# A change to a kernel

A Trainium2 kernel in raw Bass. Each change is traced through the code before it is run; then its result is given, and at the end why.

## The inputs

The reference program's inputs, by name, type and shape:

~~~text
L0_attn_x: float32 [16, 512, 256]
L0_attn_w_qkv: float32 [768, 256]
L0_attn_b_qkv: float32 [768]
L0_attn_w_proj: float32 [256, 256]
L0_attn_b_proj: float32 [256]
L0_attn_pos_independent: float32 [64, 2]
L0_ffn_kernel: bfloat16 [256, 256]
L0_ffn_input_scale: float32 [1]
L0_ffn_kernel_scale: float32 [1]
L0_ffn_bias: bfloat16 [256]
~~~

## The kernel

This version passes the check below. Parts that the changes do not touch are left out, as marked.

~~~python
import itertools
from contextlib import ExitStack
import numpy as np
import concourse.bass as bass
from concourse import mybir
P = 128
B, T, C = 16, 512, 256
H, HD = 16, 16
TT = T // P
CT = C // P
G = 4
HU = H // G
BASE = 2500
EPS = 1e-5
PAIRS = H // 2
ROWS = 4
SLOTS = 12
CHUNKS = 12
ROW = G * SLOTS
WJ = [T - P * j for j in range(TT)]
LAST_SLOT = [3, 7, 11]
QUERY_TILES = [(3,)] * 4 + [(2,)] * 4 + [(1, 0)] * 4
PV_AT = [(1, 0), (2, 3), (3, 3), (0, 0)]
PV_REST_AT = {0: (1, 3), 3: (0, 3)}
MT_AT, FIRST_MT_AT = [(0, 3), (1, 3), (2, 3), (3, 3)], (0, 2)
QK_AT = [(0, 6), (0, 9), (1, 6), (1, 9)]
V_AT = [(2, 6), (2, 9)]
FF_AT = [(2, 0), (2, 0)]
PJ_AT = [(3, 0), (3, 6)]
T_AT = (3, 9)
OUT_AT = 4
FIRST_MT_OUT_AT = (0, 3)
MAX_AT, FIRST_MAX_AT = 2, (0, 1)
QK_HI_AT, QK_LO_AT = [(0, 6), (0, 9), (1, 6), (1, 9)], [(0, 7), (0, 10), (1, 7), (1, 10)]
V_OUT_AT = [(2, 6), (2, 9)]
AH_AT = [(2, 2), (2, 3)]
FF_OUT_AT = [(2, 0), (2, 1)]
RESULT_AT = [(3, 0), (3, 6)]
NORM_AT = [(3, 1), (3, 3), (3, 4), (3, 6)]
XH_AT = [(3, 9), (3, 10)]
XL_AT = [(3, 9), (0, 2)]
INVERT_AT, LAST_INVERT_AT = (0, 8), (2, 11)
LATE_INVERT_AT, LATE_AH_AT = (1, 1), [(2, 4), (2, 5)]
LAST_DENOMINATORS_AT, LAST_INVERSES_AT = (3, 7), (3, 9)
STATS_AT, AGGR_AT = [(0, 6), (0, 6), (1, 3), (1, 3)], (1, 6)
MAGIC_AT, FIRST_MAGIC_AT = [(2, 1), (2, 2), (2, 3)], [(0, 1), (0, 3), (0, 4)]
FIRST_CHUNKS = [0, 1, 4, 5, 8, 9, 2, 3, 6, 7, 10, 11]
KINDS = ("PV", "MT", "QK", "V", "FF", "PJ", "T")
ORDER = [(KINDS[kind], i) for _, kind, i in sorted((at, kind, i) for kind, ats in enumerate(
    (PV_AT, MT_AT, QK_AT, V_AT, FF_AT, PJ_AT, [T_AT, T_AT])) for i, at in enumerate(ats))]
assert len(ORDER) % 2 == 0
MISC_BANK = {job: n % 2 for n, job in enumerate(ORDER)}
MISC_BANK["V", 0], MISC_BANK["V", 1] = MISC_BANK["V", 1], MISC_BANK["V", 0]
MASKED = -1.0e30
LEAST = -3.0e38
Q_HI, K_HI = slice(0, 2), slice(0, 3, 2)
Q_LO, K_LO = 2, 1
E4_LEAST = 2.0 ** -6
E4_MAGIC = 1.5 * 2.0 ** 20
E4_OVER = float(np.finfo(np.float32).max / np.float32(464.0))
F32 = mybir.dt.float32
F32R = mybir.dt.float32r
BF16 = mybir.dt.bfloat16
I32 = mybir.dt.int32
ALU = mybir.AluOpType
ACT = mybir.ActivationFunctionType
AX_X = mybir.AxisListType.X
AX_XY = mybir.AxisListType.XY
def due(jobs, g, k, lag=0):
    return [i for i, (jg, jk) in enumerate(jobs) if SLOTS * jg + jk == SLOTS * g + k - lag]
def position_tables():
    dim = C // 2
    freqs = (1.0 / BASE ** (np.arange(dim, dtype=np.float64) / dim))[: dim - C // 4].astype(np.float32)
    angle = np.arange(T, dtype=np.float64)[None, :] * freqs.astype(np.float64)[:, None]
    c, s = np.cos(angle).reshape(8, 8, T), np.sin(angle).reshape(8, 8, T)
    q = np.concatenate([c, s], axis=1).reshape(P, T)
    k = np.concatenate([c - s, c + s], axis=1).reshape(P, T)
    return [a.reshape(4, 32, T).swapaxes(0, 1).reshape(P, T).astype(np.float32) for a in (q, k)]
def build(nc, x, w_qkv, b_qkv, w_proj, b_proj, pos, ffn_w, s_in, s_k, ffn_b, feat_q, feat_k, out):
    with ExitStack() as ctx:
        def sb(name, shape, dt):
            return ctx.enter_context(nc.sbuf_tensor(name, shape, dt))
        def ps(name, shape):
            return ctx.enter_context(nc.psum_tensor(name, shape, F32))
        def sem(name):
            return ctx.enter_context(nc.semaphore(name))
        STK = sb("stacks", [P, PAIRS, 2, T], F32R)
        EXT = sb("low_features", [P, PAIRS // 2, 2, T], F32R)
        PROBS = sb("probs", [P, HU * (T + sum(WJ))], F32)
        X = sb("x_ring", [P, 4, TT, C], F32)
        XN = sb("xn", [P, TT, C], F32)
        XH = sb("xnT_hi", [P, CT, T], F32R)
        XL = sb("xnT_lo", [P, CT, T], F32R)
        QKP = sb("qk_parts", [P, 2, ROWS, 2, T], F32R)
        VA = sb("v_ones", [P, TT, H, HD, 2], F32)
        VS = sb("v_rows", [P, TT, C], F32)
        OT = sb("out_T", [P, T], F32)
        AS = sb("attn", [P, 2, CT, T], F32)
        DEN = sb("denominators", [P, T // 8], F32)
        RT = sb("last_inverses_T", [P, 2, TT * HU], F32)
        RTX = sb("last_inverses_T_wide", [P, 2, TT * HU, HD], F32)
        RDEN = sb("denominators_inv", [P, T // 8], F32)
        AH = sb("attn_hi", [P, CT, T], F32R)
        AL = sb("attn_lo", [P, CT, T], F32R)
        XB = sb("xnT_bf16", [P, CT, T], BF16)
        QZ = sb("quant_work", [P, 2, CT, T], F32)
        QT, QM = QZ[:, 0], QZ[:, 1]
        QE = XN[:, :, :].rearrange("p t c -> p (t c)").rearrange("p (a n) -> p a n", n=T)
        XQ = sb("xq", [P, CT, T], BF16)
        Y1 = XB[:, :, :].rearrange("p a n -> p (a n)").rearrange("p (t c) -> p t c", c=C)
        MX = sb("row_max", [P, 2, HU * 2 * TT], F32)
        MH = sb("row_max_hi", [P, 2, HU * 2 * TT], F32R)
        SGN = sb("part_sign", [HU * 2 * TT, 2], F32)
        MTS = sb("neg_max_T", [HU * 2 * TT, 2, P], F32R)
        ST6 = sb("bn_six", [P, TT, 6], F32)
        MV = sb("mean_var", [P, TT, 2], F32)
        VE = sb("var_eps", [P, TT], F32)
        RSTD = sb("rstd", [P, TT], F32)
        NH = sb("neg_half", [P, TT], F32)
        NM = sb("neg_mean", [P, TT], F32)
        NMR = sb("neg_mean_rstd", [P, TT], F32)
        WH = sb("w_qkvT_hi", [P, CT, 3 * C], F32R)
        WL = sb("w_qkvT_lo", [P, CT, 3 * C], F32R)
        PH = sb("w_projT_hi", [P, CT, C], F32R)
        PL = sb("w_projT_lo", [P, CT, C], F32R)
        KQ = sb("ffn_w_q", [P, CT, C], BF16)
        IDF = sb("ident_f32", [P, P], F32)
        NID = sb("neg_ident", [P, P], F32R)
        CMQ = sb("causal_mask_q", [P, T], BF16)
        BQ = sb("b_qkv", [P, 6], F32)
        BP = sb("b_proj", [P, C], F32)
        BF = sb("b_ffn", [P, C], BF16)
        SC = sb("ffn_scales", [P, 5], F32)
        POS = sb("pos_col", [P, 1], F32)
        HEAD = sb("same_head", [P, P], F32)
        ROWC = sb("rows_of_head", [P, 4], F32)
        CSUM = sb("const_bias", [P, 2], F32)
        CPART = sb("const_bias_parts", [P, 5, 2], F32)
        CLO = sb("const_bias_hi", [P, 2], F32R)
        RB = QE
# ... lines 141 to 148 left out
        SB_ = [ps(f"score_{i}", [P, 512]) for i in "abc"]
        STB = [ps(f"scoreT_{i}", [P, 512]) for i in "abc"]
        MBS = [ps("misc_a", [P, 512]), ps("misc_b", [P, 512])]
        w_loaded = sem("qk_weights_loaded")
        wv_loaded = sem("v_weights_loaded")
        bq_loaded = sem("qk_bias_loaded")
        bq_scaled = sem("q_bias_scaled")
        bp_ready = sem("v_bias_projected")
        bp_made = sem("biases_added")
        first_pair = sem("first_pair_loaded")
        sign_step = sem("part_sign_steps")
        rows_made = sem("head_rows_made")
        head_made = sem("same_head_steps")
        csum_ready = sem("const_bias_in_psum")
        csum_copied = sem("const_bias_copied")
        cpart_step = sem("const_bias_steps")
        const_made = sem("const_rows_made")
        small_loaded = sem("small_inputs_loaded")
        consts_made = sem("constants_made")
        ident_steps = sem("identity_steps")
        feat_raw = sem("features_loaded_raw")
        setup_T = sem("setup_transposed")
        setup_hi = sem("setup_hi_written")
        setup_lo = sem("setup_lo_written")
        setup_step = sem("setup_vector_steps")
        feat_hi = sem("feature_hi_written")
        feat_parts = sem("feature_parts_made")
        feat_loaded = [sem(f"low_features{g}_loaded") for g in range(2)]
        kq_step = sem("ffn_weight_steps")
        kq_made = sem("ffn_weights_quantised")
        x_loaded = sem("x_loaded")
        bn_done = sem("bn_stats_done")
        mv_done = sem("mean_var_done")
        ve_done = sem("var_eps_done")
        nm_done = sem("neg_mean_done")
        rstd_done = sem("rstd_done")
        nmr_done = sem("neg_mean_rstd_done")
        xn_ready = sem("xn_ready")
        t_ready = sem("xnT_in_psum")
        xb_ready = sem("xnT_bf16_written")
        xh_ready = sem("xnT_hi_written")
        xl_ready = sem("xnT_lo_written")
        qk_ready = sem("qk_in_psum")
        qh_ready = sem("qk_hi_written")
        qc_ready = sem("first_qk_hi_copied")
        ql_ready = sem("qk_lo_written")
        stack_loaded = [sem(f"stack{g}_loaded") for g in range(G)]
        max_loaded = [sem(f"max{g}_in_stack") for g in range(G)]
        s_ready = sem("scores_in_psum")
        max_done = sem("chunk_max_done")
        mh_done = sem("max_hi_written")
        mt_ready = sem("max_T_in_psum")
        mts_ready = sem("max_T_written")
        st_ready = sem("scoresT_in_psum")
        exp_done = sem("exp_done")
        mask_done = sem("probs_masked")
        pv_done = sem("pv_done")
        ot_ready = sem("out_T_written")
        ot_stored = [sem(f"out_T{i}_regrouped") for i in range(2)]
        den_loaded = [sem(f"denominators{i}_regrouped") for i in range(2)]
        rc_ready = sem("denominators_inverted")
        rc_stored = sem("inverses_stored")
        rb_loaded = sem("inverses_spread")
        lt_ready = sem("last_denominators_transposed")
        li_ready = sem("last_denominators_inverted")
        lw_ready = sem("last_inverses_widened")
        ly_ready = sem("last_inverses_in_psum")
        la_ready = sem("last_heads_in_psum")
        lc_ready = sem("last_heads_copied")
        lp_done = sem("last_first_half_projected")
        div_done = sem("attn_divided")
        ah_ready = sem("attn_hi_written")
        al_ready = sem("attn_lo_written")
        v_ready = sem("v_in_psum")
        vs_ready = sem("v_rows_written")
        va_ready = sem("v_beside_ones")
        qt_done = sem("quant_t_done")
        qz_done = sem("quant_over_done")
        qk_magic = sem("quant_guard_done")
        qe_done = sem("quant_exponent_done")
        qm_done = sem("quant_magic_done")
        qr_done = sem("quant_rounded")
        xq_ready = sem("xq_ready")
        ff_ready = sem("ffn_in_psum")
        y1_ready = sem("y1_written")
        y2_ready = sem("y2_written")
        xp_ready = sem("x_plus_bias")
# ... lines 236 to 239 left out
        def probs(g, j):
            if j == 0:
                o, w, at = HU * T * (g % 2), T, slice(0, T)
            elif j == 1:
                o, w, at = 2 * HU * T, WJ[1], slice(0, WJ[1])
            else:
                o, w, at = 2 * HU * T + HU * WJ[1], WJ[2] + WJ[3], slice(0, WJ[2]) if j == 2 else slice(WJ[2], WJ[2] + WJ[3])
            return PROBS[:, o:o + HU * w].rearrange("p (h n) -> p h n", h=HU)[:, :, at]
        def by_pairs(a):
            return a.rearrange("p (i j) -> p j i", j=4)
        def pair_rows(u):
            return slice(u % 4, P, 4)
        def head_rows(h):
            return slice(64 * (h % 2) + h // 2, 64 * (h % 2) + 64, 4)
        def qk_part(m, part):
            at = ((Q_HI, Q_LO), (K_HI, K_LO))[m % 2][part]
            return QKP[:, m // 2, at, m % 2, :]
        def misc_of(kind, i):
            return MBS[MISC_BANK[kind, i]]
        def probs_slot(g, k):
            if k < 8:
                return probs(g, k // 4)[:, k % 4, :]
            o = 2 * HU * T + HU * WJ[1] + (WJ[2] + WJ[3]) * (k % 4)
            return PROBS[:, o:o + WJ[2] + WJ[3]]
        def rows_of(h):
            return slice(64 * (h % 2), 64 * (h % 2) + 64), h // 2
        def max_rows(g, h):
            o, u = 64 * (h % 2), (HU * g + h) // 2
            if g < 2:
                return EXT[o + 32:o + 34, u, 0, :].bitcast(F32)
            return STK[o + 11:o + 16:4, u, 0, :].bitcast(F32)
        def send_max(eng, g, heads=range(HU)):
            for h in heads:
                eng.dma_start(max_rows(g, h), MTS[2 * TT * h:2 * TT * h + 2 * TT, g % 2, :].bitcast(F32)) \
                    .then_inc(max_loaded[g], 16)
        def wait_alone(eng, always, *pairs):
            held = [(s, v if isinstance(v, int) else eng.compute_val(v)) for s, v in pairs]
            eng.wait_ge(*always)
            for s, v in held:
                eng.wait_ge(s, v)
        def send_attn(eng, b, g):
            r = 64 * (g % 2)
            eng.dma_start(attn_row(b)[r:r + HU * HD, g // 2, :], OT[0:P:2, :]).then_inc(ot_stored[g % 2], 16)
            eng.dma_start(DEN[32 * g:32 * g + 32, :], OT[1:P:2 * HD, :]).then_inc(den_loaded[g % 2], 16)
        def store_last(eng, t):
            eng.wait_ge(out_ready, 2 * B + t + 1)
            eng.dma_start(out[B - 1:B, P * t:P * t + P, :].rearrange("o p c -> p (o c)"), x_slot(B - 1)[:, t, :]) \
                .then_inc(out_stored, 16)
        recips = nc.dram_tensor("recips", (H, T), F32, kind="Internal").ap()
        def attn_row(b):
            return AS[:, bass.ds(b % 2, 1), :, :].rearrange("p o a n -> p (o a) n")
        def x_slot(b):
            return X[:, bass.ds(b % 4, 1), :, :].rearrange("p o t c -> p (o t) c")
        block = ctx.enter_context(nc.Block())
        @block.sync
        def _(sp):
            def load_x(b):
                sp.dma_start(x_slot(b), x[bass.ds(b, 1), :, :].rearrange("o (t p) c -> p (o t) c", p=P)) \
                    .then_inc(x_loaded, 16)
            def load_stack(b, g):
                for u in (2 * g, 2 * g + 1):
                    sp.dma_start(STK[:, u, :, :].bitcast(F32), QKP[pair_rows(u), u // 4, :, :, :].bitcast(F32)) \
                        .then_inc(stack_loaded[g], 16)
            def load_max(b, g):
                sp.wait_ge(mts_ready, 4 * b + g + 1)
                send_max(sp, g)
            def regroup(b, g, early):
                if g == 0 and not early:
                    wait_alone(sp, (w_loaded, 16), (al_ready, b), (rc_ready, b), (ot_ready, 4 * b + g + 1))
                else:
                    sp.wait_ge(ot_ready, 4 * b + g + 1)
                send_attn(sp, b, g)
            def store_recips(b):
                wait_alone(sp, (w_loaded, 16), (rc_ready, b + 1), (rb_loaded, 32 * (b + 1)))
                sp.dma_start(recips.rearrange("h (e j) -> (h e) j", e=8), RDEN[:, :]).then_inc(rc_stored, 16)
            def spread_recips(b, last):
                if not last:
                    wait_alone(sp, (w_loaded, 16), (rc_stored, 16 * (b + 1)), (t_ready, 2 * (b + 3)))
                else:
                    sp.wait_ge(rc_stored, 16 * (b + 1))
                    sp.wait_ge(qm_done, 2 * B)
                for ct in range(CT):
                    src = recips[8 * ct:8 * ct + 8, :].unsqueeze(1).broadcast_to([8, HD, T])
                    sp.dma_start(RB[:, ct, :], src).then_inc(rb_loaded, 16)
            def first_heads_recips():
                sp.wait_ge(rc_ready, B)
                sp.wait_ge(rb_loaded, 32 * B)
                sp.dma_start(recips[0:8, :].rearrange("h (e j) -> (h e) j", e=8), RDEN[0:64, :]).then_inc(rc_stored, 16)
                sp.wait_ge(rc_stored, 16 * B)
                sp.wait_ge(div_done, B - 1)
                sp.dma_start(RB[:, 0, :], recips[0:8, :].unsqueeze(1).broadcast_to([8, HD, T])).then_inc(rb_loaded, 16)
            sp.sem_inc(out_stored, 16)
            sp.sem_inc(rb_loaded, 32)
            sp.sem_inc(stack_loaded[0], 16)
            load_x(0)
            sp.dma_start(w_raw[:, 0:4, :], w_qkv[0:2 * C, :].rearrange("(m p) c -> p m c", p=P)).then_inc(w_loaded, 16)
            sp.dma_start(w_raw[:, 4:6, :], w_qkv[2 * C:3 * C, :].rearrange("(m p) c -> p m c", p=P)) \
                .then_inc(wv_loaded, 16)
            sp.dma_start(BQ[:, 4:6], b_qkv[2 * C:3 * C].rearrange("(m p) -> p m", p=P),
                         allow_slow_non_contiguous=True).then_inc(small_loaded, 16)
            sp.dma_start(SC[:, 0:1], s_in.partition_broadcast(P)).then_inc(small_loaded, 16)
# ... lines 341 to 347 left out
            def load_low_features(g):
                for h in range(HU * g, HU * g + HU):
                    o = 64 * (h % 2)
                    sp.dma_start(EXT[o:o + 32, h // 2, :, :].bitcast(F32),
                                 ext_raw[head_rows(h), :, :, :].bitcast(F32)).then_inc(feat_loaded[g], 16)
            sp.wait_ge(feat_parts, 1)
            sp.wait_ge(consts_made, 3)
            load_low_features(0)
            sp.wait_ge(ql_ready, 2)
            sp.wait_ge(qc_ready, 2)
            for u, loaded in enumerate((first_pair, stack_loaded[0])):
                sp.dma_start(STK[:, u, :, :].bitcast(F32), QKP[pair_rows(u), 0, :, :, :].bitcast(F32)).then_inc(loaded, 16)
            load_stack(0, 1)
            sp.wait_ge(ql_ready, 4)
            sp.wait_ge(qc_ready, 4)
            sp.wait_ge(const_made, 2)
            load_low_features(1)
            sp.wait_ge(mts_ready, 1)
            send_max(sp, 0, (0, 1))
            load_stack(0, 2)
            def store_out(b):
                sp.wait_ge(out_ready, 2 * (b + 1))
                sp.dma_start(out[bass.ds(b - 1, 1), :, :].rearrange("o (t p) c -> p (o t) c", p=P),
                             x_slot(b + 3)).then_inc(out_stored, 16)
            def body(b, first, last, load):
                if not first:
                    sp.wait_ge(st_ready, ROW * b)
                load_stack(b, 3)
                if load:
                    if not first:
                        sp.wait_ge(out_stored, 16 * b)
                    sp.wait_ge(x_loaded, 16 * (b + 2))
                    load_x(b + 2)
                if last:
                    load_max(b, 1)
                if not first:
                    regroup(b - 1, 3, False)
                if not last:
                    load_max(b, 1)
                if not first:
                    store_recips(b - 1)
                if not last:
                    wait_alone(sp, (w_loaded, 16), (st_ready, ROW * b + SLOTS),
                               (ql_ready, 4 * (b + 1) + 2))
                    load_stack(b + 1, 0)
                if not first:
                    spread_recips(b - 1, last)
                load_max(b, 2)
                regroup(b, 0, first)
                if not last:
                    wait_alone(sp, (w_loaded, 16), (st_ready, ROW * b + 2 * SLOTS))
                    load_stack(b + 1, 1)
                load_max(b, 3)
                regroup(b, 1, first)
                if last:
                    first_heads_recips()
                if not last:
                    wait_alone(sp, (w_loaded, 16), (st_ready, ROW * b + 3 * SLOTS),
                               (ql_ready, 4 * (b + 1) + 4))
                    load_stack(b + 1, 2)
                if not last:
                    load_max(b + 1, 0)
                regroup(b, 2, first)
                if not first and not last:
                    store_out(b)
            body(0, True, False, True)
            with sp.Fori(1, B - 2) as b:
                body(b, False, False, True)
            body(B - 2, False, False, False)
            body(B - 1, False, True, False)
            store_out(B - 1)
            for t in (0, 2):
                store_last(sp, t)
            sp.wait_ge(out_stored, 16 * (B + 4))
        @block.tensor
        def _(pe):
            mm = nc.tensor.matmul
            bank_read = [None, None]
            def done(kind, i, b):
                return {"V": (vs_ready, 2 * b + i + 3), "T": (xl_ready, 2 * b + i + 5),
                        "QK": (ql_ready, 4 * b + i + 5), "FF": (y1_ready, 2 * b + i + 1),
                        "PV": (ot_ready, 4 * b + (i + 1) % G), "PJ": (out_ready, 2 * b + i + 1), "MT": (mts_ready, 4 * b + i + 2)}[kind]
            def misc(kind, i, b):
                n = MISC_BANK[kind, i]
                if bank_read[n]:
                    pe.wait_ge(*bank_read[n])
                bank_read[n] = done(kind, i, b)
                return MBS[n]
            def split3(o, a, b_, n):
                (ah, al), (bh, bl) = a, b_
                for ct in range(CT):
                    for i, (l, r) in enumerate(((ah, bh), (ah, bl), (al, bh))):
                        last = mm(o, l(ct), r(ct), start=(ct == 0 and i == 0), stop=(ct == CT - 1 and i == 2))
                return last
            def job_T(b, ct):
                if ct == 0:
                    pe.wait_ge(xn_ready, TT * (b + 1))
                bank = misc("T", ct, b - 2)
                for t in range(TT):
                    last = nc.tensor.transpose(bank[:, P * t:P * t + P], XN[:, t, P * ct:P * ct + P], IDF[:, :])
                last.then_inc(t_ready, 1)
            def job_QK(b, m):
                col = P * [0, 2, 1, 3][m]
                if m == 0:
                    pe.wait_ge(xl_ready, 2 * (b + 1))
                bank = misc("QK", m, b - 1)
                split3(bank[:, :], (lambda ct: WH[:, ct, col:col + P], lambda ct: WL[:, ct, col:col + P]),
                       (lambda ct: XH[:, ct, :], lambda ct: XL[:, ct, :]), T).then_inc(qk_ready, 1)
            def by_tokens(bank, i, ah, al, bh, bl):
                for t in (2 * i, 2 * i + 1):
                    o = bank[:, C * (t % 2):C * (t % 2) + C]
                    last = split3(o, (lambda ct: ah[:, ct, P * t:P * t + P], lambda ct: al[:, ct, P * t:P * t + P]),
                                  (bh, bl), C)
                return last
            def job_V(b, i):
                by_tokens(misc("V", i, b - 1), i, XH, XL, lambda ct: WH[:, ct, 2 * C:3 * C], lambda ct: WL[:, ct, 2 * C:3 * C]) \
                    .then_inc(v_ready, 1)
            def job_PJ(b, i):
                if i == 0:
                    pe.wait_ge(al_ready, b + 2)
                by_tokens(misc("PJ", i, b + 1), i, AH, AL, lambda ct: PH[:, ct, :], lambda ct: PL[:, ct, :]).then_inc(pj_ready, 1)
            def job_FF(b, i):
                if i == 0:
                    pe.wait_ge(xq_ready, b + 1)
                    pe.wait_ge(kq_made, 1)
                bank = misc("FF", i, b)
                for t in (2 * i, 2 * i + 1):
                    for ct in range(CT):
                        last = mm(bank[:, C * (t % 2):C * (t % 2) + C], XQ[:, ct, P * t:P * t + P], KQ[:, ct, :],
                                  start=(ct == 0), stop=(ct == CT - 1))
                last.then_inc(ff_ready, 1)
            def job_MT(b, g):
                pe.wait_ge(mh_done, 4 * b + g + 1)
                bank = misc("MT", (g - 1) % G, b if g else b - 1)
                mm(bank[0:HU * 2 * TT, 0:P], MX[:, g % 2, :], IDF[:, :], start=True, stop=False, is_transpose=True)
                mm(bank[0:HU * 2 * TT, 0:P], MH[:, g % 2, :], NID[:, :], start=False, stop=True).then_inc(mt_ready, 1)
            def scores(b, g, c, n=None):
                early = n is not None
                n = CHUNKS * g + c if n is None else n
                rows, u = rows_of(HU * g + (c % 4 ^ 1))
                if c == 0 and not early:
                    pe.wait_ge(stack_loaded[g], 32 * (b + 1))
                if n >= 3 or not early:
                    pe.wait_ge(max_done, ROW * b + n - 2)
                o = 0
                for qt in QUERY_TILES[c]:
                    w = P * (qt + 1)
                    last = mm(SB_[n % 3][:, o:o + w], STK[rows, u, 0, P * qt:P * qt + P], STK[rows, u, 1, 0:w],
                              start=True, stop=True)
                    o += w
                    if qt == QUERY_TILES[c][-1]:
                        last.then_inc(s_ready, 1)
                    yield
            def scores_T(b, g, k, first):
                n = SLOTS * g + k
                rows, u = rows_of(HU * g + k % 4)
                if k == 0:
                    if isinstance(b, int) and b == 0 and g < 2:
                        pe.wait_ge(feat_loaded[g], 64)
                    pe.wait_ge(max_loaded[g], 64 * (b + 1))
                if n >= 3 or not first:
                    pe.wait_ge(exp_done, ROW * b + n - 2)
                tiles = [k // 4] if k < 8 else [2, 3]
                o = 0
                for j in tiles:
                    bank = STB[n % 3][:, o:o + WJ[j]]
                    o += WJ[j]
                    last = mm(bank, STK[rows, u, 1, P * j:P * j + P], STK[rows, u, 0, P * j:T], start=True, stop=(g >= 2))
                    if g < 2:
# ... lines 517 to 522 left out
            def in_turn(*streams):
                streams = list(streams)
                while streams:
                    streams = [x for x in streams if next(x, streams) is not streams]
            def pv(b, g, tiles, then):
# ... lines 528 to 531 left out
                elif then and g < 3:
                    job_MT(*then)
                bank = misc_of("PV", g)
                for j in tiles:
                    pe.wait_ge(mask_done, 12 * b + 3 * g + min(j, 2) + 1)
# ... lines 537 to 547 left out
            def warm(n, bank):
                for _ in range(n):
                    mm(bank[:, :], CMQ[:, 0:P], CMQ[:, :], start=True, stop=True)
            pe.wait_ge(ident_steps, 5)
            warm(8, SB_[0])
            pe.wait_ge(w_loaded, 16)
            for ct in range(CT):
                for m in range(4):
# ... lines 556 to 566 left out
            pe.wait_ge(feat_raw, 48)
            mm(STB[1][:, 0:2], HEAD[:, :], POS[:, 0:1].broadcast_to([P, 2]), start=True, stop=True).then_inc(csum_ready, 1)
            warm(8, STB[2])
            pe.wait_ge(setup_lo, 2)
# ... lines 571 to 584 left out
            def project_bias():
                pe.wait_ge(setup_lo, 4)
                pe.wait_ge(bq_scaled, 1)
                for ct in range(CT):
                    for i, w in enumerate((PH, PL)):
                        last = mm(STB[0][:, 0:C], BQ[:, 4 + ct:5 + ct].broadcast_to([P, P]), w[:, ct, :].bitcast(F32),
                                  start=(ct == 0 and i == 0), stop=(ct == CT - 1 and i == 1))
                last.then_inc(bp_ready, 1)
            def warm_halves(n):
                for _ in range(n):
                    for half, bank in ((slice(0, 64), STB[2]), (slice(64, P), STB[1])):
                        mm(bank[:, :], STK[half, 0, 1, 0:P], STK[half, 0, 0, :], start=True, stop=True)
            job_V(0, 1)
            pe.wait_ge(first_pair, 16)
            for n, c in enumerate(FIRST_CHUNKS):
                if n == CHUNKS // 2:
                    pe.wait_ge(stack_loaded[0], 32)
# ... lines 602 to 626 left out
            def last_denominators(g):
                pe.wait_ge(ot_ready, 4 * (B - 1) + g + 1)
                for t in range(TT):
                    o = HU * (TT * (g - 2) + t)
                    last = mm(SB_[2][:, o:o + HU], OT[:, P * t:P * t + P], IDF[:, 1:P:2 * HD], start=True, stop=True)
                last.then_inc(lt_ready, 1)
            def last_inverses(g):
                r = 64 * (g % 2)
                pe.wait_ge(lw_ready, g - 1)
                for t in range(TT):
                    last = mm(SB_[0][r:r + 64, P * t:P * t + P], RTX[:, g - 2, HU * t:HU * t + HU, :].rearrange("p h d -> p (h d)"),
                              IDF[:, :], start=True, stop=True)
                last.then_inc(ly_ready, 1)
            def body(b, first, last, more):
                if not first and not last:
                    for n in range(2):
                        job = [x for x in ORDER if MISC_BANK[x] == n][-1]
                        bank_read[n] = done(*job, b - 1)
                for g in range(G):
                    nb, ng = (b, g + 2) if g < 2 else (b + 1, g - 2)
                    ahead = not (last and g >= 2)
                    for k in range(SLOTS):
                        pb, pg = (b, g - 1) if g else (b - 1, 3)
                        if ahead:
                            in_turn(scores_T(b, g, k, first), scores(nb, ng, k))
                        else:
                            in_turn(scores_T(b, g, k, first))
                        if not (first and g == 0):
                            then = None if last and g in (0, 3) else (b, g + 1) if g < 3 else (b + 1, 0)
                            if (g, k) == PV_AT[pg]:
                                pv(pb, pg, range(1) if pg in PV_REST_AT else range(TT), None if pg in PV_REST_AT else then)
                            if pg in PV_REST_AT and (g, k) == PV_REST_AT[pg]:
                                pv(pb, pg, range(1, TT), then)
                        if (first or last) and (g, k) == FIRST_MT_AT:
                            job_MT(b, 1)
                        if last and (g, k) == LAST_DENOMINATORS_AT:
                            pe.wait_ge(max_done, ROW * B)
                            last_denominators(2)
                        if last and (g, k) == LAST_INVERSES_AT:
                            last_inverses(2)
                        if not last:
                            for i in due(QK_AT, g, k):
                                job_QK(b + 1, i)
                            for i in due(V_AT, g, k):
                                job_V(b + 1, i)
                        for i in due(FF_AT, g, k):
                            job_FF(b, i)
                        if not first:
                            for i in due(PJ_AT, g, k):
                                job_PJ(b - 1, i)
                        if (g, k) == T_AT and more:
                            for i in range(CT):
                                job_T(b + 2, i)
            body(0, True, False, True)
            with pe.Fori(1, B - 2) as b:
                body(b, False, False, True)
            body(B - 2, False, False, False)
            body(B - 1, False, True, False)
            pv(B - 1, 3, range(TT), None)
            banks = STB + [MBS[1 - MISC_BANK["PV", 3]]]
            everything, first_half, last_half = (slice(0, P), 0), (slice(0, 64), 1), (slice(64, P), 1)
            def last_PJ(part, a, w, start=False, stop=False, signal=None):
                rows, ct = part
                for t in range(TT):
                    last = mm(banks[t][:, 0:C], a[rows, ct, P * t:P * t + P], w[rows, ct, :], start=start, stop=stop)
                    if signal is not None:
                        last.then_inc(signal, 1)
            pe.wait_ge(exp_done, ROW * B)
            pe.wait_ge(out_ready, 2 * B)
            pe.wait_ge(ah_ready, 2 * B - 1)
            last_PJ(everything, AH, PH, start=True)
            last_PJ(everything, AH, PL)
            last_denominators(3)
            mm(SB_[1][64:P, :], IDF[:, 0:P:2], OT[:, :], start=True, stop=True).then_inc(la_ready, 1)
            pe.wait_ge(al_ready, B + 1)
            last_PJ(everything, AL, PH)
            last_inverses(3)
            pe.wait_ge(ah_ready, 2 * B)
            last_PJ(first_half, AH, PH)
            last_PJ(first_half, AH, PL)
            pe.wait_ge(al_ready, B + 2)
            last_PJ(first_half, AL, PH, signal=lp_done)
            pe.wait_ge(lp_done, TT)
            pe.wait_ge(ah_ready, 2 * B + 1)
            last_PJ(last_half, AH, PH)
            last_PJ(last_half, AH, PL)
            pe.wait_ge(al_ready, B + 3)
            last_PJ(last_half, AL, PH, stop=True, signal=pj_ready)
        @block.scalar
        def _(act):
            A = nc.scalar.activation
            act.dma_start(fq_raw, feat_q).then_inc(feat_raw, 16)
            act.dma_start(fk_raw, feat_k).then_inc(feat_raw, 16)
            act.dma_start(POS[:, :], pos.rearrange("a b -> (a b)").rearrange("(p o) -> p o", o=1)) \
                .then_inc(feat_raw, 16)
            for m in range(4):
                act.dma_start(BQ[:, m:m + 1], b_qkv[P * m:P * m + P].rearrange("(j i) -> i j", j=4),
                              allow_slow_non_contiguous=True).then_inc(bq_loaded, 16)
            def V_evac(b, i, n=None):
                act.wait_ge(v_ready, 2 * b + (i if n is None else n) + 1)
                if i == 0 and not (isinstance(b, int) and b == 0):
                    act.wait_ge(va_ready, b)
                A(VS[:, 2 * i:2 * i + 2, :], misc_of("V", i)[:, :].rearrange("p (t c) -> p t c", c=C), ACT.Copy).then_inc(vs_ready, 1)
            def XH_evac(b, ct):
                act.wait_ge(t_ready, 2 * b + ct + 1)
                A(XH[:, ct, :], misc_of("T", ct)[:, :], ACT.Copy).then_inc(xh_ready, 1)
            def XB_evac(b, ct):
                A(XB[:, ct, :], misc_of("T", ct)[:, :], ACT.Copy).then_inc(xb_ready, 1)
            def QK_evac(b, m):
                act.wait_ge(qk_ready, 4 * b + m + 1)
                for g in ((0, 1) if m < 2 else (2, 3)):
                    act.wait_ge(stack_loaded[g], 32 * b)
                bias = [0, 2, 1, 3][m]
                A(qk_part(m, 0), misc_of("QK", m)[:, :].unsqueeze(1).broadcast_to([P, 2, T]), ACT.Identity, bias=BQ[:, bias:bias + 1]).then_inc(qh_ready, 1)
            def max_hi(b, g):
                act.wait_ge(max_done, ROW * b + CHUNKS * (g + 1))
                whole = MX[:, g % 2, :].rearrange("p (h i t) -> p h i t", i=2, t=TT)[:, :, 1, :]
                both = MH[:, g % 2, :].rearrange("p (h i t) -> p i h t", i=2, t=TT)
                A(both, whole.unsqueeze(1).broadcast_to([P, 2, HU, TT]), ACT.Copy).then_inc(mh_done, 1)
            def max_T(b, g):
                if isinstance(b, int) and b == 0 and g == 0:
                    act.wait_ge(sign_step, 2)
                act.wait_ge(mt_ready, 4 * b + g + 1)
                A(MTS[:, g % 2, :], misc_of("MT", (g - 1) % G)[0:HU * 2 * TT, 0:P], ACT.Copy, scale=SGN[:, 1:2]) \
                    .then_inc(mts_ready, 1)
            def normalise(b, t):
                if t == 0:
                    act.wait_ge(t_ready, 2 * b)
                    if not (isinstance(b, int) and b == 1):
                        act.wait_ge(qm_done, 2 * b)
                wait_alone(act, (w_loaded, 16), (nmr_done, b + 1))
                A(XN[:, t, :], x_slot(b)[:, t, :], ACT.Identity, scale=RSTD[:, t:t + 1], bias=NMR[:, t:t + 1]) \
                    .then_inc(xn_ready, 1)
            for ct in range(CT):
                act.wait_ge(setup_T, ct + 1)
                A(WH[:, ct, 0:C], SB_[ct][:, 0:C], ACT.Copy, scale=HD ** -0.5)
                A(WH[:, ct, C:2 * C], SB_[ct][:, C:2 * C], ACT.Copy).then_inc(setup_hi, 1)
            act.wait_ge(bq_loaded, 64)
            A(BQ[:, 0:2], BQ[:, 0:2], ACT.Copy, scale=HD ** -0.5).then_inc(bq_scaled, 1)
            act.wait_ge(nmr_done, 1)
            for t in range(TT):
                A(XN[:, t, :], x_slot(0)[:, t, :], ACT.Identity, scale=RSTD[:, t:t + 1], bias=NMR[:, t:t + 1]) \
                    .then_inc(xn_ready, 1)
            for ct in range(CT):
                XH_evac(0, ct)
            act.wait_ge(csum_ready, 1)
            A(CSUM[:, :], STB[1][:, 0:2], ACT.Copy).then_inc(csum_copied, 1)
            for ct in range(CT):
                act.wait_ge(xl_ready, ct + 1)
                XB_evac(0, ct)
            act.wait_ge(bq_scaled, 1)
            def first_QK_evac(m):
                act.wait_ge(qk_ready, m + 1)
                bias = [0, 2, 1, 3][m]
                A(qk_part(m, 0)[:, 0, :], misc_of("QK", m)[:, :], ACT.Identity, bias=BQ[:, bias:bias + 1]).then_inc(qh_ready, 1)
                act.wait_ge(qh_ready, m + 1)
                A(qk_part(m, 0)[:, 1, :], qk_part(m, 0)[:, 0, :].bitcast(F32), ACT.Copy).then_inc(qc_ready, 1)
            for m in (0, 1):
                first_QK_evac(m)
            act.wait_ge(setup_T, 3)
            A(WH[:, :, 2 * C:3 * C], SB_[2][:, :].rearrange("p (a c) -> p a c", c=C), ACT.Copy).then_inc(setup_hi, 1)
            for m in (2, 3):
                first_QK_evac(m)
            for t in range(TT):
                normalise(1, t)
            for n, i in enumerate((1, 0)):
                V_evac(0, i, n)
            max_hi(0, 0)
# ... lines 795 to 797 left out
            act.wait_ge(setup_T, 4)
            A(PH[:, :, :], STB[0][:, :].rearrange("p (a c) -> p a c", c=C), ACT.Copy).then_inc(setup_hi, 1)
            act.wait_ge(qz_done, 1)
            for ct in range(CT):
# ... lines 802 to 804 left out
            def out_T(b, g, skip_wait):
                act.wait_ge(pv_done, 4 * b + g + 1)
                if not skip_wait:
                    before = (g - 1) % 2, 16 * (2 * b + (g + 1) // 2)
                    act.wait_ge(ot_stored[before[0]], before[1])
                    act.wait_ge(den_loaded[before[0]], before[1])
                if g == 3 and isinstance(b, int) and b == B - 1:
                    act.wait_ge(lt_ready, 1)
                A(OT[:, :], misc_of("PV", g)[:, :], ACT.Copy).then_inc(ot_ready, 1)
            def attn_hi(b, ct):
                if ct == 0:
                    act.wait_ge(div_done, b + 1)
                    act.wait_ge(pj_ready, 2 * (b + 1))
                A(AH[:, ct, :], attn_row(b)[:, ct, :], ACT.Copy).then_inc(ah_ready, 1)
            def body(b, first, last, more):
                for g in range(G):
                    for k in range(SLOTS):
# ... lines 822 to 840 left out
                        if not last:
                            for i in due(QK_HI_AT, g, k):
                                QK_evac(b + 1, i)
                            for i in due(V_OUT_AT, g, k):
# ... lines 845 to 856 left out
                        for i in due(FF_OUT_AT, g, k):
                            act.wait_ge(ff_ready, 2 * b + i + 1)
                            if i == 0 and not last:
                                act.wait_ge(qz_done, b + 2)
                            A(Y1[:, 2 * i:2 * i + 2, :], misc_of("FF", i)[:, :].rearrange("p (t c) -> p t c", c=C),
                              ACT.Identity, scale=SC[:, 3:4]).then_inc(y1_ready, 1)
            body(0, True, False, True)
            with act.Fori(1, B - 2) as b:
# ... lines 865 to 868 left out
            def last_hi(n, rows, ct):
                act.wait_ge(div_done, B + n)
                A(AH[rows, ct, :], last_attn[rows, ct, :], ACT.Copy).then_inc(ah_ready, 1)
            act.wait_ge(pj_ready, 2 * B)
            last_hi(0, slice(0, P), 0)
            last_hi(1, slice(0, 64), 1)
            out_T(B - 1, 3, False)
            act.wait_ge(la_ready, 1)
            A(last_attn[64:P, 1, :], SB_[1][64:P, :], ACT.Copy).then_inc(lc_ready, 1)
            last_hi(2, slice(64, P), 1)
            for t in (1, 3):
                store_last(act, t)
        @block.vector
        def _(dve):
            V = nc.vector
            def stats(b, t):
                if t == 0:
                    dve.wait_ge(x_loaded, 16 * (b + 1))
                V.bn_stats(ST6[:, t, :], x_slot(b)[:, t, :]).then_inc(bn_done, 1)
            def aggregate(b):
                if not (isinstance(b, int) and b == 0):
                    dve.wait_ge(ve_done, b)
                    dve.wait_ge(nm_done, b)
                for t in range(TT):
                    wait_alone(dve, (x_loaded, 16), (bn_done, 4 * b + t + 1))
                    V.bn_aggr(MV[:, t, :], ST6[:, t, :]).then_inc(mv_done, 1)
            def T_lo(b, ct):
                if isinstance(b, int) and b == 0:
                    dve.wait_ge(xh_ready, ct + 1)
                else:
                    dve.wait_ge(xb_ready, 2 * b + ct + 1)
                V.tensor_tensor(XL[:, ct, :], misc_of("T", ct)[:, :], XH[:, ct, :].bitcast(F32), ALU.subtract) \
                    .then_inc(xl_ready, 1)
            def QK_lo(b, m):
                bias = [0, 2, 1, 3][m]
                dve.wait_ge(qh_ready, 4 * b + m + 1)
                V.scalar_tensor_tensor(out=qk_part(m, 1), in0=misc_of("QK", m)[:, :], scalar=BQ[:, bias:bias + 1],
                                       in1=qk_part(m, 0)[:, 0, :].bitcast(F32), op0=ALU.add, op1=ALU.subtract) \
                    .then_inc(ql_ready, 1)
            def chunk_max(b, g, c, n=None):
                n, h, o = CHUNKS * g + c if n is None else n, c % 4 ^ 1, 0
                wait_alone(dve, (x_loaded, 16), (s_ready, ROW * b + n + 1))
                for qt in QUERY_TILES[c]:
                    w = P * (qt + 1)
                    bank = SB_[n % 3][:, o:o + w]
                    o += w
                    last = V.tensor_tensor_reduce(bank, bank, CMQ[:, T - w:T], 1.0, LEAST, ALU.add, ALU.max,
                                                  MX[:, g % 2, 8 * h + 4 + qt:8 * h + 5 + qt])
                last.then_inc(max_done, 1)
            def invert(b):
                for i in range(2):
                    dve.wait_ge(den_loaded[i], 32 * (b + 1))
                V.reciprocal(RDEN[:, :], DEN[:, :]).then_inc(rc_ready, 1)
            def result(b, i):
                dve.wait_ge(pj_ready, 2 * b + i + 3)
                dve.wait_ge(xy_ready, b + 1)
                xs = x_slot(b + 4)[:, 2 * i:2 * i + 2, :]
                V.tensor_tensor(xs, misc_of("PJ", i)[:, :].rearrange("p (t c) -> p t c", c=C), xs, ALU.add) \
                    .then_inc(out_ready, 1)
            def quant_magic(b, part):
# ... lines 929 to 942 left out
            def then(ins):
                step[0] += 1
                ins.then_inc(setup_step, 1)
                dve.wait_ge(setup_step, step[0])
# ... lines 947 to 991 left out
            dve.wait_ge(consts_made, 1)
            for n, c in enumerate(FIRST_CHUNKS):
                chunk_max(0, 0, c, n)
            dve.wait_ge(kq_step, 3)
# ... lines 996 to 1010 left out
            def invert_last(g):
                dve.wait_ge(lt_ready, g - 1)
                o = HU * TT * (g - 2)
                V.reciprocal(RT[:, g - 2, :], SB_[2][:, o:o + HU * TT]).then_inc(li_ready, 1)
                dve.wait_ge(li_ready, g - 1)
                V.tensor_copy(RTX[:, g - 2, :, :], RT[:, g - 2, :].unsqueeze(2).broadcast_to([P, TT * HU, HD])).then_inc(lw_ready, 1)
            def body(b, first, last, more):
                for g in range(G):
                    nb, ng = (b, g + 2) if g < 2 else (b + 1, g - 2)
                    ahead = not (last and g >= 2)
                    for k in range(SLOTS):
                        if ahead:
                            chunk_max(nb, ng, k)
                        if not last:
                            for i in due(XL_AT, g, k):
                                if not (first and g == 0) and (g < 3 or more):
                                    T_lo(b + 1 if g < 3 else b + 2, i)
                            for i in due(QK_LO_AT, g, k):
                                QK_lo(b + 1, i)
                        if not first:
# ... lines 1031 to 1057 left out
            def last_lo(n, rows, ct):
                dve.wait_ge(ah_ready, 2 * B - 1 + n)
                V.tensor_tensor(AL[rows, ct, :], at[rows, ct, :], AH[rows, ct, :].bitcast(F32), ALU.subtract).then_inc(al_ready, 1)
# ... lines 1061 to 1080 left out
        def _(pool):
            GP = nc.gpsimd
            def rstd(b):
                if isinstance(b, int) and b == 0:
                    pool.wait_ge(mv_done, 4)
                else:
                    wait_alone(pool, (ident_steps, 3), (mv_done, 4 * b + 4), (nmr_done, b))
                GP.tensor_scalar(VE[:, :], MV[:, :, 1], 1.0, EPS, ALU.mult, ALU.add).then_inc(ve_done, 1)
                pool.wait_ge(ve_done, b + 1)
                GP.tensor_tensor(RSTD[:, :], VE[:, :], NH[:, :], ALU.pow).then_inc(rstd_done, 1)
                GP.tensor_scalar(NM[:, :], MV[:, :, 0], -1.0, 0.0, ALU.mult, ALU.add).then_inc(nm_done, 1)
                pool.wait_ge(nm_done, b + 1)
                pool.wait_ge(rstd_done, b + 1)
                GP.tensor_tensor(NMR[:, :], NM[:, :], RSTD[:, :], ALU.mult).then_inc(nmr_done, 1)
            def quant_scale(b):
                if isinstance(b, int) and b == 0:
                    pool.wait_ge(xb_ready, 2)
                else:
                    wait_alone(pool, (ident_steps, 3), (xb_ready, 2 * (b + 1)), (xq_ready, b))
                GP.tensor_scalar(QT, XB[:, :, :], SC[:, 2:3], 1.0, ALU.mult, ALU.mult).then_inc(qt_done, 1)
                GP.tensor_scalar(QM, XB[:, :, :], SC[:, 2:3], E4_OVER, ALU.mult, ALU.mult).then_inc(qz_done, 1)
                wait_alone(pool, (ident_steps, 3), (qz_done, b + 1))
                GP.tensor_scalar(QM, QM, 0.0, E4_MAGIC, ALU.mult, ALU.add).then_inc(qk_magic, 1)
            def quant_round(b):
                pool.wait_ge(qm_done, 2 * (b + 1))
                GP.tensor_tensor(QT, QT, QM, ALU.add).then_inc(qr_done, 1)
            def quant_write(b):
                pool.wait_ge(qr_done, b + 1)
                pool.wait_ge(ff_ready, 2 * b)
                GP.tensor_tensor(XQ[:, :, :], QT, QM, ALU.subtract).then_inc(xq_ready, 1)
            def mask(b, g, i):
                wait_alone(pool, (ident_steps, 3), (exp_done, ROW * b + SLOTS * g + LAST_SLOT[i] + 1))
                for j in ((0,), (1,), (2, 3))[i]:
                    d = probs(g, j)[:, :, 0:P]
                    last = GP.affine_select(out=d, in_=d, compare_op=ALU.is_ge, fill=0.0, base=0,
                                            pattern=[[0, HU], [1, P]], channel_multiplier=-1)
                last.then_inc(mask_done, 1)
            def ffn_bias(b):
                pool.wait_ge(y1_ready, 2 * (b + 1))
                GP.tensor_tensor(Y1[:, :, :], Y1[:, :, :], BF[:, :].unsqueeze(1).broadcast_to([P, TT, C]),
                                 ALU.add).then_inc(y2_ready, 1)
            def add_ffn(b):
                pool.wait_ge(y2_ready, b + 1)
                pool.wait_ge(xp_ready, b + 1)
                xs = x_slot(b + 4)
                GP.tensor_tensor(xs, xs, Y1[:, :, :], ALU.add).then_inc(xy_ready, 1)
            def add_bias(b):
                pool.wait_ge(xn_ready, TT * (b + 1))
                pool.wait_ge(bp_made, 1)
                xs = x_slot(b)
                GP.tensor_tensor(xs, xs, BP[:, :].unsqueeze(1).broadcast_to([P, TT, C]), ALU.add) \
                    .then_inc(xp_ready, 1)
            def v_beside_ones(b):
                if isinstance(b, int) and b == 0:
                    pool.wait_ge(vs_ready, 2)
                else:
                    wait_alone(pool, (ident_steps, 3), (vs_ready, 2 * (b + 1)), (pv_done, 4 * b))
                GP.tensor_scalar(VA[:, :, :, :, 0].rearrange("p t h d -> p (t h d)"), VS[:, :, :].rearrange("p t c -> p (t c)"),
                                 1.0, 0.0, ALU.mult, ALU.add).then_inc(va_ready, 1)
            def divide(b):
                at = attn_row(b)
                wait_alone(pool, (ident_steps, 3), (rb_loaded, 32 * (b + 2)), (ot_stored[0], 32 * (b + 1)),
                           (ot_stored[1], 32 * (b + 1)))
                GP.tensor_tensor(at, at, RB, ALU.mult).then_inc(div_done, 1)
            def attn_parts(b):
                at = attn_row(b)
                wait_alone(pool, (ident_steps, 3), (ah_ready, 2 * (b + 1)))
                GP.tensor_tensor(AL[:, :, :], at, AH[:, :, :].bitcast(F32), ALU.subtract) \
                    .then_inc(al_ready, 1)
            def const_rows():
                def row(d, n):
                    return ROWC[:, d:d + 1].broadcast_to([P, n])
                q, k = QKP[:, 1, ROWS - 1, 0, :], QKP[:, 1, ROWS - 1, 1, :]
                pool.wait_ge(rows_made, 1)
# ... lines 1155 to 1163 left out
                pool.wait_ge(cpart_step, 6)
                GP.tensor_tensor(k, CPART[:, 3, 0:1].broadcast_to([P, T]), CPART[:, 4, 0:1].broadcast_to([P, T]), ALU.add) \
                    .then_inc(const_made, 1)
            pool.sem_inc(al_ready, 1)
# ... lines 1168 to 1185 left out
            rstd(0)
            for step, (sign, base) in enumerate(((1, 0), (-1, HD - 1))):
                pool.wait_ge(head_made, step + 1)
                GP.affine_select(out=HEAD[:, :], in_=HEAD[:, :], compare_op=ALU.is_ge, fill=0.0, base=base,
# ... lines 1190 to 1238 left out
_INS = ["L0_attn_x", "L0_attn_w_qkv", "L0_attn_b_qkv", "L0_attn_w_proj", "L0_attn_b_proj",
        "L0_attn_pos_independent", "L0_ffn_kernel", "L0_ffn_input_scale", "L0_ffn_kernel_scale", "L0_ffn_bias"]
def kernel(**inputs):
# ... lines 1242 to 1247 left out
    def give(name, a):
        arrays[name] = a
        args.append(nc.dram_tensor(name, a.shape, _mybir.dt.from_np(a.dtype), kind="ExternalInput").ap())
# ... lines 1251 to 1254 left out
    args.append(nc.dram_tensor("out", (B, T, C), F32, kind="ExternalOutput").ap())
# ... lines 1256 to 1259 left out
~~~

## The check

Each version is built for the chip and then run in the instruction-level simulator with its race detector on. The run must end, and the outputs must be finite and agree with the reference within bounds. A version can fail by a data race, a semaphore race, a deadlock, NaN or inf, wrong values, a read of memory that it has not written, or a refusal by the build. The simulator fills memory that was never written with NaN and refuses most reads of bytes that still belong to an earlier tile.

## Change 1, to the kernel above

~~~diff
--- before.py
+++ after.py
@@ -31,7 +31,7 @@
 OUT_AT = 4
 FIRST_MT_OUT_AT = (0, 3)
 MAX_AT, FIRST_MAX_AT = 2, (0, 1)
-QK_HI_AT, QK_LO_AT = [(0, 6), (0, 9), (1, 6), (1, 9)], [(0, 7), (0, 10), (1, 7), (1, 10)]
+QK_HI_AT, QK_LO_AT = [(0, 6), (0, 9), (1, 6), (1, 9)], [(0, 7), (0, 10), (1, 7), (1, 9)]
 V_OUT_AT = [(2, 6), (2, 9)]
 AH_AT = [(2, 2), (2, 3)]
 FF_OUT_AT = [(2, 0), (2, 1)]
@@ -190,6 +190,7 @@
         xl_ready = sem("xnT_lo_written")
         qk_ready = sem("qk_in_psum")
         qh_ready = sem("qk_hi_written")
+        k_second = sem("last_k_hi_second")
         qc_ready = sem("first_qk_hi_copied")
         ql_ready = sem("qk_lo_written")
         stack_loaded = [sem(f"stack{g}_loaded") for g in range(G)]
@@ -403,7 +404,7 @@
                     first_heads_recips()
                 if not last:
                     wait_alone(sp, (w_loaded, 16), (st_ready, ROW * b + 3 * SLOTS),
-                               (ql_ready, 4 * (b + 1) + 4))
+                               (ql_ready, 4 * (b + 1) + 4), (k_second, b + 1))
                     load_stack(b + 1, 2)
                 if not last:
                     load_max(b + 1, 0)
@@ -737,7 +738,13 @@
                 for g in ((0, 1) if m < 2 else (2, 3)):
                     act.wait_ge(stack_loaded[g], 32 * b)
                 bias = [0, 2, 1, 3][m]
-                A(qk_part(m, 0), misc_of("QK", m)[:, :].unsqueeze(1).broadcast_to([P, 2, T]), ACT.Identity, bias=BQ[:, bias:bias + 1]).then_inc(qh_ready, 1)
+                if m == 3:
+                    A(qk_part(m, 0)[:, 0, :], misc_of("QK", m)[:, :], ACT.Identity, bias=BQ[:, bias:bias + 1]).then_inc(qh_ready, 1)
+                    wait_alone(act, (w_loaded, 16), (qh_ready, 4 * (b + 1)))
+                    A(qk_part(m, 0)[:, 1, :], qk_part(m, 0)[:, 0, :].bitcast(F32), ACT.Copy).then_inc(k_second, 1)
+                else:
+                    A(qk_part(m, 0), misc_of("QK", m)[:, :].unsqueeze(1).broadcast_to([P, 2, T]), ACT.Identity,
+                      bias=BQ[:, bias:bias + 1]).then_inc(qh_ready, 1)
             def max_hi(b, g):
                 act.wait_ge(max_done, ROW * b + CHUNKS * (g + 1))
                 whole = MX[:, g % 2, :].rearrange("p (h i t) -> p h i t", i=2, t=TT)[:, :, 1, :]
~~~

### Trace

1. The diff, hunk by hunk.
- Hunk 1: `QK_LO_AT[3]` moves from (1, 10) to (1, 9). It shifts the VectorE job `QK_lo(b + 1, 3)` one slot earlier; touches `qh_ready`, `ql_ready`, `max_done`, the misc bank of ("QK", 3) and `QKP`.
- Hunk 2: one new semaphore, `k_second`.
- Hunk 3: the SP wait before `load_stack(b + 1, 2)` gains `(k_second, b + 1)`.
- Hunk 4: in `QK_evac`, for m == 3, one broadcast activation becomes two: PSUM to `qk_part(3, 0)[:, 0, :]` (increments `qh_ready`), a wait `(qh_ready, 4 * (b + 1))`, then an SBUF copy to `qk_part(3, 0)[:, 1, :]` (increments `k_second`).

2. The bytes. For m = 3, `qk_part(3, 0)` is `QKP[:, 1, K_HI, 1, :]` with `K_HI = slice(0, 3, 2)`, that is rows 0 and 2, shape [128, 2, 512]. The first activation writes row 0; the copy reads row 0 and writes row 2. `QK_lo` writes `qk_part(3, 1)`, row `K_LO = 1`, and reads row 0 with the bank. So VectorE never touches row 2, and both engines only read row 0 after it is written.

3. Legality of operands. The first activation has a [128, 512] fp32 PSUM input, a [128, 1] bias `BQ[:, 3:4]` (bias = [0, 2, 1, 3][3] = 3) and a float32r SBUF output. The copy reads row 0 through `.bitcast(F32)` and writes a float32r row, SBUF to SBUF, partitions from dim 0, 4-byte elements. ScalarE reads PSUM and reads and writes SBUF. The value copied is already rounded to float32r, so row 2 receives the value the broadcast gave it. No SBUF or PSUM is added.

4. Semaphore total. Counting the printed `sem(...)` lines with the lists (2 + 4 + 4 + 2 + 2) gives under 90, with a few more in lines 236 to 239. The Trainium skill, "Trainium Kernel Development and Optimization", gives 256 per NeuronCore, of which some are reserved; one more fits.

5. Does the ScalarE wait cover the write of row 0? `qh_ready` gains 4 in setup (`first_QK_evac` for m = 0..3) and 1 per `QK_evac`, in order m = 0..3. `QK_evac` is called as `QK_evac(b + 1, i)`; call its argument b'. After the first activation of m = 3 completes, the count is 4b' + 4. The wait is `4 * (b + 1)` with b = b', also 4b' + 4. Trip b' = 1: 8 against 8. Trip b' = 8: 36 against 36. Trip b' = 15: 64 against 64. The increment sits on the activation itself, and the Trainium skill, "PSUM — Partial Sum Buffer", states that such updates fire on completion. The same-engine read of row 0 is therefore ordered. The value agrees with VectorE's `dve.wait_ge(qh_ready, 4 * b + m + 1)` = 4b' + 4. `(w_loaded, 16)` was met in setup.

6. Does `k_second` count correctly on SP? It gains 1 per `QK_evac(b', 3)`, b' = 1..15, so it equals b' after row b' is copied. SP `body(b)` waits for b + 1 before `load_stack(b + 1, 2)`: body 0 waits 1, body 7 waits 8, body 14 waits 15, the last count reached. Body 15 has `last` set and skips both sides. One producer, one monotone count: no two increments can stand in for each other.

7. Who else reads row 2 of `QKP[:, 1]`? `load_stack(b, g)` reads `QKP[pair_rows(u), u // 4]` for u = 2g, 2g + 1, so index 1 is read for g = 2 (u = 4, 5) and g = 3 (u = 6, 7). `load_stack(b + 1, 2)` follows the new wait. `load_stack(b + 1, 3)` is issued at the head of the next SP body, after that wait in SP's program order. For row 0, setup has `sp.wait_ge(qc_ready, 4)` ahead of `load_stack(0, 2)` and `load_stack(0, 3)`. `ext_raw` is defined in left-out lines; `load_low_features` runs only in setup. Every printed DMA read of row 2 stands behind a completion wait.

8. Is row 2 overwritten while a DMA still reads it? `QK_evac(b', 3)` keeps `act.wait_ge(stack_loaded[g], 32 * b)` for g = 2, 3. Each `load_stack` adds 32, so 32b' means the loads for rows 0..b'-1 have landed; the loads for row b' are not issued until `k_second` reaches b'. The copy comes later on ScalarE than those waits. Closed by that loop.

9. PSUM bank. Before, ScalarE read the bank once and VectorE followed on `qh_ready`. Now the only ScalarE read of the bank is the first activation, still carrying `qh_ready`; the copy does not touch PSUM. TensorE reuses the bank after `done("QK", 3, b)` = `(ql_ready, 4b + 8)`, which follows both reads. No two engines share the bank at once.

10. Can the earlier `QK_lo` close a cycle? VectorE at (1, 9) runs `chunk_max(b, 3, 9)`, then `QK_lo(b + 1, 3)`. The chain it waits on: `qh_ready` from ScalarE's `QK_evac` at (1, 9), which needs `qk_ready` 4b' + 4 from TensorE's `job_QK(b + 1, 3)` at `QK_AT[3]` = (1, 9). TensorE at (1, 9) first runs `scores(b, 3, 9)` with n = 45, waiting for `max_done >= 48b + 43`, which is chunk n = 42, VectorE slot (1, 6). Its `scores_T` waits `exp_done >= 48b + 19`, ScalarE slot (1, 6). `job_QK` waits `bank_read`, the previous job in that bank. Sorted ORDER: PV3, MT0, QK0, QK1, PV0, MT1, QK2, QK3, so QK3 has index 7, bank 1, and its predecessor there is MT1, `mts_ready` 4b + 3, a ScalarE job tied to (1, 3). None needs VectorE work after (1, 9). The order of `ql_ready` increments stays m = 0..3: (0, 7), (0, 10), (1, 7), (1, 9).

11. What did the move jump over? `chunk_max(b, 3, 10)`, plus any VectorE job placed at (1, 9) or (1, 10) in the left-out part of `body`. Among the printed constants, `STATS_AT` has (1, 3), `AGGR_AT` (1, 6), `LATE_INVERT_AT` (1, 1), `XL_AT` (3, 9) and (0, 2); none falls on those slots. Chunk n = 46 (`max_done` 48b + 47) is needed by TensorE at n = 49, slot (2, 1), after `job_QK`. ScalarE's `max_hi(b, 3)` needs `max_done` 48b + 48; lines 822 to 840 that place it are left out, and `MAX_AT` is 2, a slot index in a later group since chunk 47 is made at (1, 11). The `stack_loaded[3] >= 32b'` wait in `QK_evac` is fed by `load_stack(b, 3)` at the head of SP body b, needing only `st_ready >= 48b`. VectorE stalls longer but is released.

12. The new waits and deadlock. ScalarE waits on its own instruction just issued, which completes unaided. SP waits on `k_second`, produced at ScalarE (1, 9), while it already waits there for `st_ready >= 48b + 36`, the end of group 2. ScalarE at (1, 9) needs nothing SP issues after that point. `wait_alone` now holds three computed values on SP inside `Fori`; `regroup` already holds three in one call, and the added values are few. The Trainium skill does not say how many registers an engine has.

13. Weighing. No race, miscount or cycle was found in the printed lines. The riskiest new access is the ScalarE copy reading row 0 straight after ScalarE wrote it, closed by `wait_alone(act, (w_loaded, 16), (qh_ready, 4 * (b + 1)))`; the next is the DMA read of row 2, closed by `(k_second, b + 1)`. What remains is the unseen part of the ScalarE and VectorE bodies and register use at build. The forecast is that this version passes.

Verdict before the run: it passes the check (chance of passing: 88 in 100).

### Result

The version passed the check.

## Why change 1 passed

A near version failed with a data race:

~~~text
PsumBankConflict: PSUM bank conflict (core 0): DVE READ(misc_b) and the earlier Activation READ(misc_b) both use PSUM bank 7, partitions 0-31, and nothing orders them: the earlier instruction is Activation instruction #77 and engine DVE is only synchronized with Activation instructions through #76.
Prior Instruction I-2856 : ACT Activation out=[dt.float32r@qk_parts_set+6656:[[8192, 128], [1, 512]]] in=[dt.float32@misc_b_set:[[512, 128], [1, 512]], dt.float32@b_qkv_set+3:[[6, 128], [1, 1]], 1, 0] func=ActivationFunctionType.Identity  update:S[last_k_hi_second]++1
[cut]
~~~

From that version to this one:

~~~diff
--- before.py
+++ after.py
@@ -468,11 +468,9 @@
                     pe.wait_ge(al_ready, b + 2)
                 by_tokens(misc("PJ", i, b + 1), i, AH, AL, lambda ct: PH[:, ct, :], lambda ct: PL[:, ct, :]).then_inc(pj_ready, 1)
-            def job_FF(b, i, k_read):
+            def job_FF(b, i):
                 if i == 0:
                     pe.wait_ge(xq_ready, b + 1)
                     pe.wait_ge(kq_made, 1)
                 bank = misc("FF", i, b)
-                if i == 1 and k_read:
-                    pe.wait_ge(k_second, b + 1)
                 for t in (2 * i, 2 * i + 1):
                     for ct in range(CT):
@@ -674,5 +672,5 @@
                                 job_V(b + 1, i)
                         for i in due(FF_AT, g, k):
-                            job_FF(b, i, not last)
+                            job_FF(b, i)
                         if not first:
                             for i in due(PJ_AT, g, k):
@@ -742,6 +740,7 @@
                 bias = [0, 2, 1, 3][m]
                 if m == 3:
-                    for n, written in enumerate((qh_ready, k_second)):
-                        A(qk_part(m, 0)[:, n, :], misc_of("QK", m)[:, :], ACT.Identity, bias=BQ[:, bias:bias + 1]).then_inc(written, 1)
+                    A(qk_part(m, 0)[:, 0, :], misc_of("QK", m)[:, :], ACT.Identity, bias=BQ[:, bias:bias + 1]).then_inc(qh_ready, 1)
+                    wait_alone(act, (w_loaded, 16), (qh_ready, 4 * (b + 1)))
+                    A(qk_part(m, 0)[:, 1, :], qk_part(m, 0)[:, 0, :].bitcast(F32), ACT.Copy).then_inc(k_second, 1)
                 else:
                     A(qk_part(m, 0), misc_of("QK", m)[:, :].unsqueeze(1).broadcast_to([P, 2, T]), ACT.Identity,
~~~

The place most open to breaking was the PSUM bank of ("QK", 3), `misc_b`. VectorE's `QK_lo` reads that bank as soon as `dve.wait_ge(qh_ready, 4 * b + m + 1)` passes, so `qh_ready` has to cover ScalarE's last read of the bank, unless the later ScalarE read waits for VectorE's. In this version it does: the first activation is the only ScalarE read of `misc_of("QK", m)`, and the second copy takes `qk_part(m, 0)[:, 0, :].bitcast(F32)` from SBUF, behind `(qh_ready, 4 * (b + 1))`.

The near version filled both rows from PSUM in `for n, written in enumerate((qh_ready, k_second))`. There `qh_ready` came from the first read, and VectorE had no wait on `k_second`. The message names that second read: I-2856, input `misc_b_set`, update of `last_k_hi_second`, Activation #77, with DVE synchronized only through #76. The DVE read is likely `QK_lo` for m = 3; the cut message does not print it.

The rule comes from the Trainium skill, "PSUM — Partial Sum Buffer": two engines on one bank and quadrant at once collide, read against read included, with an error status and wrong data. The message agrees with it. The original kernel was protected because one broadcast activation read the bank once and carried `qh_ready`. This version on a chip: not run.

The trace in hindsight. The forecast was right. Step 9 decided it: the only ScalarE read of the bank carries `qh_ready` and the copy does not touch PSUM. Step 13 ranked the same-engine read of row 0 as riskiest, while the near run points at the bank. Step 4 miscounted: the printed `sem(...)` lines of the kernel give 93 semaphores, not under 90; its conclusion stands, since the 256 on the core, of which some are reserved, leave room for one more. Steps 4, 7 and 11 rested on left-out lines: the remaining semaphores, `ext_raw`, the VectorE jobs and the placing of `max_hi`, which step 11 inferred from `MAX_AT`. Step 12 left register use open. The result settles the build, register use and absence of deadlock in the simulator, and nothing about the chip.

To carry over. When one ScalarE evacuation of a PSUM bank is split in two, check that the semaphore which releases another engine's access to that bank covers ScalarE's last read of it, or that the later ScalarE read waits for that engine's access, as `XB_evac` does behind `xl_ready` in setup; reads by two engines in the same bank and quadrant also conflict when nothing orders them.
